# A change to a kernel

A Trainium2 kernel in raw Bass. Each change is traced through the code before it is run; then its result is given, and at the end why.

## The inputs

The reference program's inputs, by name, type and shape:

~~~text
x: float32 [32, 512, 64, 64]
L0_conv_conv1_w: float32 [128, 512]
L0_conv_bn1_g: float32 [128]
L0_conv_bn1_b: float32 [128]
L0_conv_bn1_m: float32 [128]
L0_conv_bn1_v: float32 [128]
L0_conv_q_w: float32 [64, 128]
L0_conv_bnq_g: float32 [64]
L0_conv_bnq_b: float32 [64]
L0_conv_bnq_m: float32 [64]
L0_conv_bnq_v: float32 [64]
L0_conv_k_w: float32 [16, 128]
L0_conv_v_w: float32 [32, 128]
L0_conv_bnv_g: float32 [32]
L0_conv_bnv_b: float32 [32]
L0_conv_bnv_m: float32 [32]
L0_conv_bnv_v: float32 [32]
L0_conv_emb: float32 [16, 15, 15]
L0_conv_bn2_g: float32 [128]
L0_conv_bn2_b: float32 [128]
L0_conv_bn2_m: float32 [128]
L0_conv_bn2_v: float32 [128]
L0_conv_conv3_w: float32 [512, 128]
L0_conv_bn3_g: float32 [512]
L0_conv_bn3_b: float32 [512]
L0_conv_bn3_m: float32 [512]
L0_conv_bn3_v: float32 [512]
~~~

## The kernel

This version passes the check below.

~~~python
from contextlib import ExitStack
import concourse.bass as bass
from concourse import mybir
F32 = mybir.dt.float32
BF16 = mybir.dt.bfloat16
ALU = mybir.AluOpType
ACT = mybir.ActivationFunctionType
AX_X = mybir.AxisListType.X
P = 128
EPS = 1e-5
GROUPS = 32
R = 15
PAD = (R - 1) // 2
BY, BX = 8, 8
PIX = BY * BX
WY, WX = BY + R - 1, BX + R - 1
WIN = WY * WX
NT = 4
LASTW = WIN - (NT - 1) * P
NPART = 3
SPLIT = [(0, 0), (1, 0), (2, 0), (0, 1), (1, 1), (0, 2)]
CHUNK = 1024
STAT_STEPS = [4, 5, 6, 7, 9, 10, 11, 12]
GN_AFTER = {13: "gmean", 14: "gvar", 15: "bias1"}
ROWS = 2
PARTS = BY // ROWS
POOL_TILES = [1, 2, 4, 5, 7, 8, 10, 11, 13]
VECTOR_PART = 1
WGEN_AT = [0, 3, 6, 9]
def front_order():
    return ["c0", "c1", "q0", "k0", "c2", "q1", "k1", "c3", "q2", "k2", "q3", "k3"]
def lambda_order(with_stats):
    order = []
    for i in range(16):
        if i < 15:
            order += [f"w{i + 1}.{part}" for part in range(PARTS)]
        if with_stats and i in GN_AFTER:
            order.append(GN_AFTER[i])
    return order
LEAD = [f"w0.{part}" for part in range(PARTS)] + ["cl"]
LEAD_AT = {13: 1, 14: 1, 15: 3}
def output_order(with_lead):
    order, lead = [], list(LEAD)
    for n in range(16):
        order.append(f"o{n // 4}.{n % 4}")
        for _ in range(LEAD_AT.get(n, 0) if with_lead else 0):
            order.append(lead.pop(0))
    return order
def lambda_block(nc, x, w1, bn1, wq, bnq, wk, wv, bnv, emb, bn2, w3, bn3, out):
    B, C, H, W = x.shape
    N = H * W
    CT = C // P
    MID = w1.shape[0]
    QC = wq.shape[0]
    DK = wk.shape[0]
    DV = wv.shape[0]
    HEADS = QC // DK
    KV = DV + DK
    NCH = N // CHUNK
    HALF = 512
    NBY, NXB = H // BY, W // BX
    XQ = 2
    NQ = NXB // XQ
    NBLK = NBY * XQ
    UNITS = NQ * NT
    assert MID == P and HEADS * DV == P and DV == 32 and NCH == 4 and CT == 4 and NQ == 4
    XM = (H + 2 * PAD + BY - 1) // BY
    WPAD = W + 2 * PAD
    PT = N // P
    CPG = C // GROUPS
    KC = LASTW + DK
    ECOLS = WX + BX
    EOFF = BX * WY
    xv = x.rearrange("b (c p) h w -> b p c (h w)", p=P)
    ov = out.rearrange("b (c p) h w -> b p c (h w)", p=P)
    ctx = ExitStack()
    with ctx:
        def sb(name, shape, dt=F32):
            return ctx.enter_context(nc.sbuf_tensor(name, shape, dt))
        def sem(name):
            return ctx.enter_context(nc.semaphore(name))
        X = sb("X", [P, NCH, CT, CHUNK])
        region = sb("region", [P, 2 * NBLK * HEADS * PIX])
        Q = sb("Q", [len(SPLIT) * DK, HEADS, N], BF16)
        h2 = sb("h2", [P, N])
        V = sb("V", [P, NT, NXB, NBY * DV])
        vX = sb("vX", [W, BY, XM, DV])
        vD = nc.dram_tensor("v_windows", (WPAD, WY, NBY * DV), F32, kind="Internal").ap()
        vS = sb("vS", [P, PT, DV])
        kS = sb("kS", [P, PT, DK])
        T = sb("T", [P, CHUNK])
        w1T = sb("w1T", [P, CT, MID])
        w1e = sb("w1e", [P, CT, MID])
        w3T = sb("w3T", [P, CT, P])
        wqT = sb("wqT", [P, QC])
        wkvT = sb("wkvT", [P, KV])
        grp = sb("grp", [P, P])
        ident = sb("ident", [P, P])
        qD = nc.dram_tensor("q_parts", (QC, NPART, N), BF16, kind="Internal").ap()
        Epad = sb("Epad", [len(SPLIT) * DK, ECOLS * WY], BF16)
        Elast = sb("Elast", [len(SPLIT) * DK, PIX, P], BF16)
        vbias = sb("vbias", [P, DV])
        st = sb("st", [P, CT, 2 * NCH, 6])
        mv = sb("mv", [P, CT, 2])
        par = sb("par", [P, 4, 8])
        psc = sb("psc", [P, 8])
        pbi = sb("pbi", [P, 8])
        g8 = sb("g8", [P, 4, 8])
        gmean = sb("gmean", [P, CT])
        gtmp = sb("gtmp", [P, CT])
        gve = sb("gve", [P, CT])
        gvar = sb("gvar", [P, CT])
        gsq = sb("gsq", [P, CT])
        rstd = sb("rstd", [P, CT])
        bnew = sb("bnew", [P, CT])
        rcur = sb("rcur", [P, CT])
        r1cur = sb("r1cur", [P, CT])
        bcur = sb("bcur", [P, CT])
        nb1 = sb("nb1", [P, 1])
        kst = sb("kst", [P, PT])
        clS = sb("clS", [DK, DV])
        Wt = region[:, :].rearrange("p (u b n) -> p u b n", u=2, n=HEADS * PIX)
        h1 = region[:, 0:2 * CHUNK].rearrange("p (u n) -> p u n", u=2)
        q0 = region[0:QC, 2 * CHUNK:2 * CHUNK + N // 2].bitcast(BF16)
        q12 = region[QC:2 * QC, 2 * CHUNK:2 * CHUNK + N].bitcast(BF16).rearrange("p (a n) -> p a n", a=2)
        r1 = region[QC:2 * QC, 2 * CHUNK + N:4 * CHUNK + N].rearrange("p (u n) -> p u n", u=2)
        Qv = Q[:, :, :].rearrange("p h (yb yo xb xo) -> p h xb yb yo xo", yo=BY, xb=NXB, xo=BX)
        h2v = h2[:, :].rearrange("p (y x) -> p y x", x=W)
        Vv = V[:, :, :, :].rearrange("p t xb (yb v) -> p t xb yb v", v=DV)
        o = 0
        w1r = region[:, o:o + C]; o += C
        w3r = region[:, o:o + CT * P].rearrange("p (t n) -> p t n", t=CT); o += CT * P
        wqr = region[0:QC, o:o + MID]; o += MID
        wkvr = region[0:KV, o:o + MID]; o += MID
        vbb = region[0:DV, o:o + P]; o += P
        NE = len(SPLIT) * DK
        RR = R * R
        emb6 = region[0:NE, o:o + RR]; o += RR
        eres = region[0:NE, o:o + RR]; o += RR
        epart = [region[0:NE, o + 128 * a:o + 128 * a + 128].bitcast(BF16)[:, 0:RR] for a in range(NPART)]
        o += NPART * 128
        dlt = region[0:NE, o:o + DK]; o += DK
        Esel = region[0:NE, o:o + 128].bitcast(BF16)[:, 0:RR]; o += 128
        ring = [ctx.enter_context(nc.psum_tensor(f"ring{i}", [P, CHUNK], F32)) for i in range(3)]
        acc = [ctx.enter_context(nc.psum_tensor(f"acc{i}", [P, HALF], F32)) for i in range(2)]
        setup_in = sem("setup_in")
        setup_dve = sem("setup_dve")
        setup_pool = sem("setup_pool")
        setup_act = sem("setup_act")
        setup_gp = sem("setup_gp")
        setup_scaled = sem("setup_scaled")
        setup_pe = sem("setup_pe")
        setup_edma = sem("setup_edma")
        setup_parts = sem("setup_parts")
        ring_full = [sem(f"ring_full{i}") for i in range(3)]
        x_in = [sem(f"x_in{j}") for j in range(NCH)]
        res_in = [sem(f"res_in{j}") for j in range(NCH)]
        out_done = [sem(f"out_done{j}") for j in range(NCH)]
        stats_ready = sem("stats_ready")
        gmean_ready = sem("gmean_ready")
        whole_sum = sem("whole_sum")
        half_sum = sem("half_sum")
        gvar_ready = sem("gvar_ready")
        sqrt_done = sem("sqrt_done")
        w1e_ready = sem("w1e_ready")
        nb1_ready = sem("nb1_ready")
        h1_ready = sem("h1_ready")
        qh_ready = sem("qh_ready")
        r1_ready = sem("r1_ready")
        qm_done = sem("qm_done")
        qparts_ready = sem("qparts_ready")
        q_in = sem("q_in")
        vs_ready = sem("vs_ready")
        vx_ready = sem("vx_ready")
        kmax_done = sem("kmax_done")
        kexp_done = sem("kexp_done")
        soft_ready = sem("soft_ready")
        cl_ready = sem("cl_ready")
        content_ready = sem("content_ready")
        q_out = sem("q_out")
        v_out = sem("v_out")
        v_in = sem("v_in")
        setup_vd = sem("setup_vd")
        setup_zero = sem("setup_zero")
        half_relu = sem("half_relu")
        pool_out = sem("pool_out")
        w_by_act = sem("w_by_act")
        w_by_dve = sem("w_by_dve")
        half_done = sem("half_done")
        h2_ready = sem("h2_ready")
        out_ready = sem("out_ready")
        dve_link = sem("dve_link")
        HEAD = 1
        N_VOUT = -(-WY // BY)
        VEC_TILES = [n for n in range(NCH * CT) if n not in POOL_TILES]
        W_ACT = (PARTS - 1) * UNITS + 1
        NPOOL, NVEC = len(POOL_TILES), len(VEC_TILES)
        GN_USES = ["gmean", "gvar", "bias1"]
        FRONT = front_order()
        LAM = lambda_order(True)
        LAM_END = lambda_order(False)
        OUT = output_order(True)
        OUT_END = output_order(False)
        FIRST = len(GN_USES + FRONT + LEAD)
        PER = len(LAM) + len(FRONT) + len(OUT)
        assert PER % 3 == 0
        class Uses:
            def __init__(self, order, start, it):
                self.order, self.it = order, it
                self.at = {name: n for n, (name, _b) in enumerate(order)}
                self.start = start
            def slot(self, name):
                return (self.start + self.at[name]) % 3
            def full(self, name):
                return self.it * (PER // 3) + (self.start + self.at[name]) // 3 + 1
            def before(self, name):
                n = self.at[name] - 3
                return self.order[n] if n >= 0 else None
        def moved(name, b):
            if name == "cl":
                return cl_ready, b + 1
            if name in GN_USES:
                return {"gmean": gmean_ready, "gvar": gvar_ready, "bias1": nb1_ready}[name], b + 1
            kind = name[0]
            if kind == "w":
                i, part = (int(a) for a in name[1:].split("."))
                if i == 0:
                    return w_by_act, b * W_ACT + part + 1
                if part == VECTOR_PART:
                    return w_by_dve, b * (UNITS - 1) + i
                before = part if part < VECTOR_PART else part - 1
                return w_by_act, b * W_ACT + (PARTS - 1) * i + before + 2
            if kind == "o":
                j, t = (int(a) for a in name[1:].split("."))
                n = j * CT + t
                if n in POOL_TILES:
                    return half_sum, b * NPOOL + HEAD + POOL_TILES.index(n) + 1
                return whole_sum, b * NVEC + HEAD + VEC_TILES.index(n) + 1
            return {"c": h1_ready, "q": r1_ready, "k": vs_ready}[kind], b * NCH + int(name[1]) + 1
        def images(order, b):
            return [(name, b) for name in order]
        def uses_before_loop():
            return Uses(images(GN_USES + FRONT + LEAD, 0), 0, 0)
        def uses_in_loop(b):
            order = [(name, b + 1 if name in GN_USES else b) for name in LAM] + images(FRONT, b + 1)
            return Uses(order + [(name, b + 1 if name in LEAD else b) for name in OUT], FIRST, b)
        def uses_after_loop():
            return Uses(images(LAM_END + OUT_END, B - 1), FIRST, B - 1)
        block = ctx.enter_context(nc.Block())
        @block.sync
        def _(sp):
            def load_x(b, j):
                sp.dma_start(X[:, j, :, :], xv[b, :, :, j * CHUNK:(j + 1) * CHUNK]).then_inc(x_in[j], 16)
            def store_q(b, j):
                sp.wait_ge(qparts_ready, b * NCH + j + 1)
                cols = slice(j * CHUNK, (j + 1) * CHUNK)
                sp.dma_start(qD[:, 0, cols], q0[:, cols]).then_inc(q_out, 16)
                sp.dma_start(qD[:, 1:NPART, cols], q12[:, :, cols]).then_inc(q_out, 16)
            def spread(b):
                sp.wait_ge(vx_ready, b * BY + BY)
                for a in range(0, WY, BY):
                    n = min(BY, WY - a)
                    sp.dma_start(vD[PAD:PAD + W, a:a + n, :],
                                 vX[:, 0:n, a // BY:a // BY + NBY, :].rearrange("x r m v -> x r (m v)"))\
                        .then_inc(v_out, 16)
                sp.wait_ge(q_out, b * (32 * NCH) + 32 * NCH)
                for g, (a, _e) in enumerate(SPLIT):
                    sp.dma_start(Q[g * DK:(g + 1) * DK, :, :],
                                 qD[:, a, :].rearrange("(h k) n -> k h n", k=DK)).then_inc(q_in, 16)
                sp.wait_ge(v_out, b * (16 * N_VOUT) + 16 * N_VOUT)
                row = NBY * DV
                for t in range(NT):
                    n = P if t < NT - 1 else LASTW
                    p0 = 0 if t < NT - 1 else DK
                    src = bass.AP(vD.tensor, t * P * row, [[row, n], [BX * WY * row, NXB], [1, row]])
                    sp.dma_start(V[p0:p0 + n, t, :, :], src).then_inc(v_in, 16)
            def during_lambda(b, last):
                if not last:
                    for j in range(NCH):
                        sp.wait_ge(out_done[j], b * (16 * CT) + HEAD)
                        load_x(b + 1, j)
            def during_output(b):
                for j in range(NCH):
                    for t in range(CT):
                        n = j * CT + t
                        if n in POOL_TILES:
                            sp.wait_ge(pool_out, b * NPOOL + HEAD + POOL_TILES.index(n) + 1)
                        else:
                            sp.wait_ge(out_ready, b * NVEC + VEC_TILES.index(n) + 1)
                        sp.dma_start(ov[b, :, t, j * CHUNK:(j + 1) * CHUNK],
                                     X[:, j, t, :]).then_inc(out_done[j], 16)
            def reload(b, j):
                sp.dma_start(X[:, j, :, :], xv[b, :, :, j * CHUNK:(j + 1) * CHUNK]).then_inc(res_in[j], 16)
            for j in range(NCH):
                sp.sem_inc(out_done[j], HEAD)
                load_x(0, j)
            sp.dma_start(w1r, w1).then_inc(setup_in, 16)
            sp.dma_start(w3r, w3.rearrange("(t p) c -> p t c", p=P)).then_inc(setup_in, 16)
            sp.dma_start(wqr, wq).then_inc(setup_in, 16)
            sp.dma_start(wkvr[0:DV, :], wv).then_inc(setup_in, 16)
            sp.dma_start(wkvr[DV:KV, :], wk).then_inc(setup_in, 16)
            for g in range(len(SPLIT)):
                sp.dma_start(emb6[g * DK:(g + 1) * DK, :], emb.rearrange("k a b -> k (a b)")).then_inc(setup_in, 16)
            sp.wait_ge(setup_pool, 1)
            for n, (bn, size) in enumerate([(bn1, MID), (bn2, P), (bnq, QC), (bnv, DV)]):
                for a in range(4):
                    sp.dma_start(par[0:size, a, n:n + 1],
                                 bn[a].rearrange("(p a) -> p a", a=1)).then_inc(setup_in, 16)
            for a in range(4):
                for t in range(CT):
                    sp.dma_start(par[:, a, 4 + t:5 + t],
                                 bn3[a][t * P:(t + 1) * P].rearrange("(p a) -> p a", a=1)).then_inc(setup_in, 16)
            sp.wait_ge(setup_parts, 3)
            for g, (_a, e) in enumerate(SPLIT):
                sp.dma_start(Esel[g * DK:(g + 1) * DK, :], epart[e][g * DK:(g + 1) * DK, :]).then_inc(setup_edma, 16)
            sp.wait_ge(setup_zero, 1)
            for x0 in (0, PAD + W):
                for a in range(0, WY, BY):
                    n = min(BY, WY - a)
                    sp.dma_start(vD[x0:x0 + PAD, a:a + n, :],
                                 vX[0:PAD, 0:n, 0:NBY, :].rearrange("x r m v -> x r (m v)")).then_inc(setup_vd, 16)
            sp.wait_ge(setup_vd, 2 * N_VOUT * 16)
            for j in range(NCH):
                store_q(0, j)
            spread(0)
            with sp.Fori(0, B - 1) as b:
                u = uses_in_loop(b)
                during_lambda(b, False)
                for name in FRONT:
                    j = int(name[1])
                    if name[0] == "c":
                        sp.wait_ge(ring_full[u.slot(name)], u.full(name))
                        reload(b, j)
                    if name[0] == "k":
                        store_q(b + 1, j)
                spread(b + 1)
                during_output(b)
            e = B - 1
            during_lambda(e, True)
            for j in range(NCH):
                sp.wait_ge(out_done[j], e * (16 * CT) + HEAD)
                reload(e, j)
            during_output(e)
            for j in range(NCH):
                sp.wait_ge(out_done[j], B * 16 * CT + HEAD)
        N_SETUP_IN = 16 * (5 + len(SPLIT) + 16 + 4 * CT)
        @block.tensor
        def _(pe):
            def take(u, name):
                s = u.slot(name)
                prior = u.before(name)
                if prior:
                    pe.wait_ge(*moved(*prior))
                return ring[s], ring_full[s]
            def gn_product(u, b, name):
                if name == "gmean":
                    pe.wait_ge(stats_ready, b * 2 + 1)
                    dst, full = take(u, name)
                    nc.tensor.matmul(dst[:, 0:CT], grp[:, :], mv[:, :, 0], start=True, stop=True).then_inc(full, 1)
                elif name == "gvar":
                    pe.wait_ge(stats_ready, b * 2 + 2)
                    dst, full = take(u, name)
                    nc.tensor.matmul(dst[:, 0:CT], grp[:, :], gve[:, :], start=True, stop=True).then_inc(full, 1)
                else:
                    pe.wait_ge(w1e_ready, b + 1)
                    dst, full = take(u, name)
                    for c in range(CT):
                        last = nc.tensor.matmul(dst[:, 0:1], w1e[:, c, :], gmean[:, c:c + 1],
                                                start=(c == 0), stop=(c == CT - 1))
                    last.then_inc(full, 1)
            def front(u, b):
                for name in FRONT:
                    kind, j = name[0], int(name[1])
                    if kind == "c":
                        if j == 0:
                            for i in range(NCH):
                                pe.wait_ge(x_in[i], b * 16 + 16)
                        dst, full = take(u, name)
                        for hh in range(CHUNK // HALF):
                            for c in range(CT):
                                last = nc.tensor.matmul(dst[:, hh * HALF:(hh + 1) * HALF], w1e[:, c, :],
                                                        X[:, j, c, hh * HALF:(hh + 1) * HALF],
                                                        start=(c == 0), stop=(c == CT - 1))
                        last.then_inc(full, 1)
                    elif kind == "q":
                        pe.wait_ge(h1_ready, b * NCH + j + 1)
                        dst, full = take(u, name)
                        for hh in range(CHUNK // HALF):
                            last = nc.tensor.matmul(dst[0:QC, hh * HALF:(hh + 1) * HALF], wqT[:, :],
                                                    h1[:, j % 2, hh * HALF:(hh + 1) * HALF], start=True, stop=True)
                        last.then_inc(full, 1)
                    else:
                        dst, full = take(u, name)
                        for i in range(CHUNK // P):
                            last = nc.tensor.matmul(dst[:, i * KV:(i + 1) * KV], h1[:, j % 2, i * P:(i + 1) * P],
                                                    wkvT[:, :], start=True, stop=True)
                        last.then_inc(full, 1)
            def weights(u, i, part):
                q, t = divmod(i, NT)
                dst, full = take(u, f"w{i}.{part}")
                n = HEADS * NBLK
                for k in range(ROWS * BX):
                    yo, xo = part * ROWS + k // BX, k % BX
                    if t < NT - 1:
                        e0 = EOFF + t * P - xo * WY - yo
                        lhsT = Epad[:, e0:e0 + P]
                    else:
                        lhsT = Elast[:, yo * BX + xo, :]
                    last = nc.tensor.matmul(dst[:, k * n:(k + 1) * n], lhsT,
                                            Qv[:, :, XQ * q:XQ * (q + 1), :, yo, xo],
                                            start=(k * n % HALF == 0), stop=True, skip_group_check=True)
                last.then_inc(full, 1)
            def lead(u, b, name):
                if name == "cl":
                    pe.wait_ge(soft_ready, b * NCH + NCH)
                    dst, full = take(u, name)
                    for i in range(PT):
                        last = nc.tensor.matmul(dst[0:DK, 0:DV], kS[:, i, :], vS[:, i, :],
                                                start=(i == 0), stop=(i == PT - 1))
                    last.then_inc(full, 1)
                else:
                    if name == LEAD[0]:
                        pe.wait_ge(q_in, b * (16 * len(SPLIT)) + 16 * len(SPLIT))
                    weights(u, 0, LEAD.index(name))
            def lam(u, b, with_stats):
                pe.wait_ge(cl_ready, b + 1)
                pe.wait_ge(v_in, b * (16 * NT) + 16 * NT)
                for i in range(UNITS):
                    q, t = divmod(i, NT)
                    k = P if t < NT - 1 else KC
                    pe.wait_ge(w_by_act, b * W_ACT + (PARTS - 1) * (i + 1) + 1)
                    if i:
                        pe.wait_ge(w_by_dve, b * (UNITS - 1) + i)
                    if i == NT - 1:
                        pe.wait_ge(content_ready, b + 1)
                    for blk in range(NBLK):
                        if i < UNITS - 1 and blk in WGEN_AT:
                            weights(u, i + 1, WGEN_AT.index(blk))
                        xbi, yb = divmod(blk, NBY)
                        if t == 0 and yb == 0:
                            pe.wait_ge(h2_ready, b * NXB + HEAD + max(XQ * (q - 1) + xbi + 1, 0))
                        for h in range(HEADS):
                            last = nc.tensor.matmul(acc[xbi][h * DV:(h + 1) * DV, yb * PIX:(yb + 1) * PIX],
                                                    Vv[0:k, t, XQ * q + xbi, yb, :],
                                                    Wt[0:k, (i + 1) % 2, blk, h * PIX:(h + 1) * PIX],
                                                    start=(t == 0 and yb == 0), stop=(t == NT - 1),
                                                    skip_group_check=True)
                        if yb == NBY - 1:
                            last.then_inc(half_done, 1)
                    if with_stats and i in GN_AFTER:
                        gn_product(u, b + 1, GN_AFTER[i])
            def output(u, b, order):
                pe.wait_ge(h2_ready, b * NXB + HEAD + NXB)
                for name in order:
                    if name in LEAD:
                        lead(u, b + 1, name)
                        continue
                    j, t = (int(a) for a in name[1:].split("."))
                    dst, full = take(u, name)
                    for hh in range(CHUNK // HALF):
                        n0 = j * CHUNK + hh * HALF
                        last = nc.tensor.matmul(dst[:, hh * HALF:(hh + 1) * HALF], w3T[:, t, :],
                                                h2[:, n0:n0 + HALF], start=True, stop=True)
                    last.then_inc(full, 1)
            pe.wait_ge(setup_scaled, 1)
            pe.wait_ge(setup_pool, 3)
            for c in range(CT):
                nc.tensor.matmul(ring[0][:, c * P:(c + 1) * P], w1r[:, c * P:(c + 1) * P], ident[:, :],
                                 start=True, stop=True)
            for t in range(CT):
                nc.tensor.matmul(ring[0][:, HALF + t * P:HALF + (t + 1) * P], w3r[:, t, :], ident[:, :],
                                 start=True, stop=True)
            nc.tensor.matmul(ring[1][:, 0:QC], wqr, ident[0:QC, 0:QC], start=True, stop=True)
            nc.tensor.matmul(ring[1][:, QC:QC + KV], wkvr, ident[0:KV, 0:KV], start=True, stop=True)
            nc.tensor.matmul(ring[1][:, P:P + DV], vbb, ident[0:DV, 0:DV], start=True, stop=True).then_inc(setup_pe, 1)
            u = uses_before_loop()
            for name in GN_USES:
                gn_product(u, 0, name)
            front(u, 0)
            for name in LEAD:
                lead(u, 0, name)
            with pe.Fori(0, B - 1) as b:
                u = uses_in_loop(b)
                lam(u, b, True)
                front(u, b + 1)
                output(u, b, OUT)
            u = uses_after_loop()
            lam(u, B - 1, False)
            output(u, B - 1, OUT_END)
        def move_weights(engine_copy, u, i, part):
            m = P if i % NT < NT - 1 else KC
            n = ROWS * BX
            src = ring[u.slot(f"w{i}.{part}")][0:m, :].rearrange("m (k h b) -> m h b k", k=n, h=HEADS)
            dst = Wt[0:m, (i + 1) % 2, :, :].rearrange("m b (h y k) -> m h b y k", h=HEADS, k=n)[:, :, :, part, :]
            return engine_copy(dst, src)
        @block.scalar
        def _(act):
            def full(u, name):
                act.wait_ge(ring_full[u.slot(name)], u.full(name))
                return ring[u.slot(name)]
            def sqrt_of_var(b):
                act.wait_ge(gvar_ready, b + 1)
                nc.scalar.activation(gsq[:, :], gvar[:, :], ACT.Sqrt).then_inc(sqrt_done, 1)
            def front(u, b):
                for name in FRONT:
                    kind, j = name[0], int(name[1])
                    if kind == "c":
                        if j == 0:
                            act.wait_ge(nb1_ready, b + 1)
                        if j >= 2:
                            act.wait_ge(ring_full[u.slot(f"k{j - 2}")], u.full(f"k{j - 2}"))
                        src = full(u, name)
                        nc.scalar.activation(h1[:, j % 2, :], src[:, :], ACT.Relu, bias=nb1[:, 0:1])\
                            .then_inc(h1_ready, 1)
                    elif kind == "q":
                        src = full(u, name)
                        nc.scalar.activation(q0[:, j * CHUNK:(j + 1) * CHUNK], src[0:QC, :], ACT.Identity,
                                             bias=pbi[0:QC, 2:3]).then_inc(qh_ready, 1)
                    else:
                        act.wait_ge(r1_ready, b * NCH + j + 1)
                        nc.scalar.copy(q12[:, 0, j * CHUNK:(j + 1) * CHUNK], r1[:, j % 2, :]).then_inc(qm_done, 1)
                        if j:
                            softmax_exp(b, j - 1)
                act.wait_ge(vs_ready, b * NCH + NCH)
                for r in range(BY):
                    m0 = 0 if r >= PAD else 1
                    y0 = m0 * BY + r - PAD
                    odd = y0 % 2
                    nc.scalar.copy(vX[:, r, m0:m0 + NBY, :],
                                   vS[W * odd:W * (odd + 1), y0 // 2:PT:BY // 2, :]).then_inc(vx_ready, 1)
                softmax_exp(b, NCH - 1)
            def softmax_exp(b, j):
                cols = slice(j * (CHUNK // P), (j + 1) * (CHUNK // P))
                act.wait_ge(kmax_done, b * NCH + j + 1)
                nc.scalar.activation(kS[:, cols, :], kS[:, cols, :], ACT.Exp).then_inc(kexp_done, 1)
            def lead(u, name):
                src = full(u, name)
                if name == "cl":
                    nc.scalar.copy(clS[:, :], src[0:DK, 0:DV]).then_inc(cl_ready, 1)
                else:
                    move_weights(nc.scalar.copy, u, 0, LEAD.index(name)).then_inc(w_by_act, 1)
            def lam(u, b, with_stats):
                act.wait_ge(pool_out, b * NPOOL + HEAD)
                def move(i):
                    for part in range(PARTS):
                        if part != VECTOR_PART:
                            full(u, f"w{i}.{part}")
                            move_weights(nc.scalar.copy, u, i, part).then_inc(w_by_act, 1)
                for i in range(UNITS):
                    if i < UNITS - 1:
                        move(i + 1)
                    q, t = divmod(i, NT)
                    if t == NT - 1:
                        for xbi in range(XQ):
                            act.wait_ge(half_done, b * (XQ * UNITS) + XQ * i + xbi + 1)
                            x0 = (q * XQ + xbi) * BX
                            nc.scalar.activation(h2v[:, :, x0:x0 + BX],
                                                 acc[xbi][:, :].rearrange("p (y x) -> p y x", x=BX), ACT.Relu,
                                                 bias=pbi[:, 1:2], scale=psc[:, 1:2]).then_inc(h2_ready, 1)
                    if with_stats and GN_AFTER.get(i) == "gvar":
                        sqrt_of_var(b + 1)
            def output(u, b, order):
                for name in order:
                    if name in LEAD:
                        lead(u, name)
                        continue
                    j, t = (int(a) for a in name[1:].split("."))
                    if j * CT + t in POOL_TILES:
                        i = POOL_TILES.index(j * CT + t)
                        act.wait_ge(half_sum, b * NPOOL + HEAD + i + 1)
                        nc.scalar.activation(h1[:, i % 2, :], h1[:, i % 2, :], ACT.Relu,
                                             bias=bcur[:, t:t + 1]).then_inc(half_relu, 1)
            act.sem_inc(h2_ready, HEAD)
            act.wait_ge(setup_dve, 1)
            nc.scalar.activation(psc[:, :], par[:, 3, :], ACT.Sqrt).then_inc(setup_act, 1)
            sqrt_of_var(0)
            act.wait_ge(setup_vd, 2 * N_VOUT * 16)
            u = uses_before_loop()
            front(u, 0)
            for name in LEAD:
                lead(u, name)
            with act.Fori(0, B - 1) as b:
                u = uses_in_loop(b)
                lam(u, b, True)
                front(u, b + 1)
                output(u, b, OUT)
            u = uses_after_loop()
            lam(u, B - 1, False)
            output(u, B - 1, OUT_END)
        @block.vector
        def _(dve):
            class Chain:
                def __init__(self, base):
                    self.base, self.n = base, 0
                def __call__(self, ins):
                    self.n += 1
                    ins.then_inc(dve_link, 1)
                    dve.wait_ge(dve_link, self.base + self.n)
            def full(u, name):
                dve.wait_ge(ring_full[u.slot(name)], u.full(name))
                return ring[u.slot(name)]
            def stats_part(b, n):
                j, hh = divmod(n, 2)
                if hh == 0:
                    dve.wait_ge(x_in[j], b * 16 + 16)
                for c in range(CT):
                    last = nc.vector.bn_stats(st[:, c, n, :], X[:, j, c, hh * HALF:(hh + 1) * HALF])
                return last
            def newton(chain, v, r, t):
                chain(nc.vector.tensor_tensor(t, r, r, ALU.mult))
                chain(nc.vector.tensor_tensor(t, t, v, ALU.mult))
                chain(nc.vector.tensor_scalar(t, t, -0.5, 1.5, ALU.mult, ALU.add))
                chain(nc.vector.tensor_tensor(r, r, t, ALU.mult))
            def gn_aggregate(chain, b, last):
                chain(last)
                nc.vector.memset(gtmp[:, :], 0.0)
                for c in range(CT):
                    done = nc.vector.bn_aggr(mv[:, c, :], st[:, c, :, :].rearrange("p a s -> p (a s)"))
                done.then_inc(stats_ready, 1)
            def gn_mean(chain, u, b):
                src = full(u, "gmean")
                nc.vector.tensor_copy(gmean[:, :], src[:, 0:CT]).then_inc(gmean_ready, 1)
                dve.wait_ge(gmean_ready, b + 1)
                chain(nc.vector.tensor_tensor(gtmp[:, :], mv[:, :, 0], gmean[:, :], ALU.subtract))
                chain(nc.vector.tensor_tensor(gtmp[:, :], gtmp[:, :], gtmp[:, :], ALU.mult))
                nc.vector.tensor_tensor(gve[:, :], gtmp[:, :], mv[:, :, 1], ALU.add).then_inc(stats_ready, 1)
            def gn_var(chain, u, b):
                src = full(u, "gvar")
                nc.vector.tensor_scalar(gvar[:, :], src[:, 0:CT], EPS, None, ALU.add).then_inc(gvar_ready, 1)
                dve.wait_ge(sqrt_done, b + 1)
                chain(nc.vector.reciprocal(rstd[:, :], gsq[:, :]))
                newton(chain, gvar[:, :], rstd[:, :], gtmp[:, :])
                for c in range(CT):
                    last = nc.vector.tensor_scalar(w1e[:, c, :], w1T[:, c, :], rstd[:, c:c + 1], None, ALU.mult)
                last.then_inc(w1e_ready, 1)
                chain(nc.vector.tensor_tensor(gtmp[:, :], gmean[:, :], rstd[:, :], ALU.mult))
                chain(nc.vector.tensor_tensor(bnew[:, :], pbi[:, 4:8], gtmp[:, :], ALU.subtract))
            def gn_bias(u, b):
                src = full(u, "bias1")
                nc.vector.tensor_tensor(nb1[:, :], pbi[:, 0:1], src[:, 0:1], ALU.subtract).then_inc(nb1_ready, 1)
            def keep_for_output(chain):
                chain(nc.vector.tensor_copy(rcur[:, :], rstd[:, :]))
                chain(nc.vector.tensor_scalar(r1cur[:, :], rstd[:, :], 1.0, None, ALU.add))
                chain(nc.vector.tensor_copy(bcur[:, :], bnew[:, :]))
            def front(chain, u, b):
                for name in FRONT:
                    kind, j = name[0], int(name[1])
                    if kind == "q":
                        src = full(u, name)
                        dve.wait_ge(qh_ready, b * NCH + j + 1)
                        if j >= 2:
                            dve.wait_ge(qparts_ready, b * NCH + j - 1)
                        nc.vector.scalar_tensor_tensor(r1[:, j % 2, :], src[0:QC, :], pbi[0:QC, 2:3],
                                                       q0[:, j * CHUNK:(j + 1) * CHUNK],
                                                       ALU.add, ALU.subtract).then_inc(r1_ready, 1)
                    elif kind == "k":
                        src = full(u, name)
                        n = CHUNK // P
                        kv = src[:, 0:n * KV].rearrange("p (n c) -> p n c", c=KV)
                        chain(nc.vector.tensor_copy(kS[:, j * n:(j + 1) * n, :], kv[:, :, DV:KV]))
                        nc.vector.tensor_tensor(vS[:, j * n:(j + 1) * n, :], kv[:, :, 0:DV],
                                                vbias[:, :].unsqueeze(1).to_broadcast([P, n, DV]),
                                                ALU.add).then_inc(vs_ready, 1)
                        softmax_max(chain, j)
                        if j:
                            softmax_sum(chain, b, j - 1)
                softmax_sum(chain, b, NCH - 1)
            def k_chunk(j):
                n = CHUNK // P
                k, m = kS[:, j * n:(j + 1) * n, :], kst[:, j * n:(j + 1) * n]
                return k, m, m.unsqueeze(2).to_broadcast([P, n, DK])
            def softmax_max(chain, j):
                k, m, spread = k_chunk(j)
                chain(nc.vector.reduce_max(m, k, AX_X))
                nc.vector.tensor_tensor(k, k, spread, ALU.subtract).then_inc(kmax_done, 1)
            def softmax_sum(chain, b, j):
                k, m, spread = k_chunk(j)
                dve.wait_ge(kexp_done, b * NCH + j + 1)
                chain(nc.vector.reduce_sum(m, k, AX_X))
                chain(nc.vector.reciprocal(m, m))
                nc.vector.tensor_tensor(k, k, spread, ALU.mult).then_inc(soft_ready, 1)
            def lam(chain, u, b, with_stats):
                def move(i):
                    full(u, f"w{i}.{VECTOR_PART}")
                    move_weights(nc.vector.tensor_copy, u, i, VECTOR_PART).then_inc(w_by_dve, 1)
                dve.wait_ge(pool_out, b * NPOOL + HEAD)
                for i in range(UNITS):
                    if i < UNITS - 1:
                        move(i + 1)
                    if with_stats and i in STAT_STEPS:
                        n = STAT_STEPS.index(i)
                        last = stats_part(b + 1, n)
                        if n == len(STAT_STEPS) - 1:
                            gn_aggregate(chain, b + 1, last)
                    if with_stats:
                        if GN_AFTER.get(i) == "gmean":
                            gn_mean(chain, u, b + 1)
                        if GN_AFTER.get(i) == "gvar":
                            gn_var(chain, u, b + 1)
                        if GN_AFTER.get(i) == "bias1":
                            gn_bias(u, b + 1)
            def output(u, b):
                for n in range(NCH * CT):
                    j, t = divmod(n, CT)
                    if t == 0:
                        dve.wait_ge(res_in[j], b * 16 + 16)
                    src = full(u, f"o{j}.{t}")
                    if n in POOL_TILES:
                        i = POOL_TILES.index(n)
                        if i >= 2:
                            dve.wait_ge(pool_out, b * NPOOL + HEAD + i - 1)
                        nc.vector.scalar_tensor_tensor(h1[:, i % 2, :], X[:, j, t, :], rcur[:, t:t + 1],
                                                       src[:, :], ALU.mult, ALU.add).then_inc(half_sum, 1)
                    else:
                        i = VEC_TILES.index(n)
                        if i:
                            dve.wait_ge(out_ready, b * NVEC + i)
                        nc.vector.scalar_tensor_tensor(T[:, :], X[:, j, t, :], r1cur[:, t:t + 1], src[:, :],
                                                       ALU.mult, ALU.add).then_inc(whole_sum, 1)
                        dve.wait_ge(whole_sum, b * NVEC + HEAD + i + 1)
                        nc.vector.scalar_tensor_tensor(X[:, j, t, :], T[:, :], bcur[:, t:t + 1], X[:, j, t, :],
                                                       ALU.add, ALU.max).then_inc(out_ready, 1)
                dve.wait_ge(out_ready, b * NVEC + NVEC)
                dve.wait_ge(half_relu, b * NPOOL + NPOOL)
            dve.sem_inc(whole_sum, HEAD)
            dve.sem_inc(half_sum, HEAD)
            chain = Chain(0)
            nc.vector.memset(vX[:, :, :, :], 0.0).then_inc(setup_zero, 1)
            chain(nc.vector.memset(Epad[:, :], 0.0))
            chain(nc.vector.memset(Elast[:, :, :], 0.0))
            dve.wait_ge(setup_in, N_SETUP_IN)
            g, be, m, v = (par[:, a, :] for a in range(4))
            nc.vector.tensor_scalar(v, v, EPS, None, ALU.add).then_inc(setup_dve, 1)
            dve.wait_ge(setup_act, 1)
            chain(nc.vector.reciprocal(g8[:, 0, :], psc[:, :]))
            newton(chain, v, g8[:, 0, :], g8[:, 1, :])
            chain(nc.vector.tensor_tensor(psc[:, :], g8[:, 0, :], g, ALU.mult))
            chain(nc.vector.tensor_tensor(g8[:, 2, :], m, psc[:, :], ALU.mult))
            chain(nc.vector.tensor_tensor(pbi[:, :], be, g8[:, 2, :], ALU.subtract))
            chain(nc.vector.tensor_scalar(w1r, w1r, psc[:, 0:1], None, ALU.mult))
            for t in range(CT):
                nc.vector.tensor_scalar(w3r[:, t, :], w3r[:, t, :], psc[:, 4 + t:5 + t], None, ALU.mult)
            nc.vector.tensor_scalar(wqr, wqr, psc[0:QC, 2:3], None, ALU.mult)
            chain(nc.vector.tensor_scalar(wkvr[0:DV, :], wkvr[0:DV, :], psc[0:DV, 3:4], None, ALU.mult))
            nc.vector.tensor_copy(vbb, pbi[0:DV, 3:4].to_broadcast([DV, P])).then_inc(setup_scaled, 1)
            chain(nc.vector.tensor_copy(epart[0], emb6))
            chain(nc.vector.tensor_tensor(eres, emb6, epart[0], ALU.subtract))
            nc.vector.tensor_copy(epart[1], eres).then_inc(setup_parts, 1)
            dve.wait_ge(setup_parts, 1)
            nc.vector.tensor_tensor(epart[2], eres, epart[1], ALU.subtract).then_inc(setup_parts, 2)
            dve.wait_ge(setup_pe, 1)
            nc.vector.tensor_copy(w1T[:, :, :].rearrange("p c n -> p (c n)"), ring[0][:, 0:HALF])
            nc.vector.tensor_copy(w3T[:, :, :].rearrange("p c n -> p (c n)"), ring[0][:, HALF:2 * HALF])
            nc.vector.tensor_copy(wqT[:, :], ring[1][:, 0:QC])
            nc.vector.tensor_copy(wkvT[:, :], ring[1][:, QC:QC + KV])
            chain(nc.vector.tensor_copy(vbias[:, :], ring[1][:, P:P + DV]))
            dve.wait_ge(setup_edma, 16 * len(SPLIT))
            chain(nc.vector.tensor_copy(Epad[:, EOFF:EOFF + R * WY].rearrange("p (b a) -> p b a", a=WY)[:, :, 0:R],
                                        Esel.rearrange("p (a b) -> p b a", a=R)))
            dve.wait_ge(setup_pool, 4)
            for yo in range(BY):
                for xo in range(BX):
                    e0 = EOFF + (NT - 1) * P - xo * WY - yo
                    nc.vector.tensor_copy(Elast[:, yo * BX + xo, DK:KC], Epad[:, e0:e0 + LASTW])
            chain(nc.vector.tensor_copy(Elast[:, :, 0:DK], dlt.unsqueeze(1).to_broadcast([NE, PIX, DK])))
            u = uses_before_loop()
            for n in range(8):
                last = stats_part(0, n)
            gn_aggregate(chain, 0, last)
            gn_mean(chain, u, 0)
            gn_var(chain, u, 0)
            gn_bias(u, 0)
            keep_for_output(chain)
            front(chain, u, 0)
            pre = chain.n
            LOOP_LINKS = 29
            with dve.Fori(0, B - 1) as b:
                chain = Chain(b * LOOP_LINKS + pre)
                u = uses_in_loop(b)
                lam(chain, u, b, True)
                front(chain, u, b + 1)
                output(u, b)
                keep_for_output(chain)
                assert chain.n == LOOP_LINKS, chain.n
            chain = Chain((B - 1) * LOOP_LINKS + pre)
            u = uses_after_loop()
            lam(chain, u, B - 1, False)
            output(u, B - 1)
        @block.gpsimd
        def _(pool):
            nc.gpsimd.memset(par[:, :, :], 1.0).then_inc(setup_pool, 1)
            nc.gpsimd.memset(ident[:, :], 0.0).then_inc(setup_pool, 1)
            pool.wait_ge(setup_pool, 2)
            nc.gpsimd.affine_select(out=ident[:, :], in_=ident[:, :], compare_op=ALU.not_equal, fill=1.0, base=0,
                                    pattern=[[-1, P]], channel_multiplier=1).then_inc(setup_pool, 1)
            nc.gpsimd.memset(dlt, 0.0).then_inc(setup_gp, 1)
            n = 1
            for g in range(NPART):
                pool.wait_ge(setup_gp, n)
                nc.gpsimd.affine_select(out=dlt, in_=dlt, compare_op=ALU.not_equal, fill=1.0, base=-g * DK,
                                        pattern=[[-1, DK]], channel_multiplier=1).then_inc(setup_gp, 1)
                n += 1
            nc.gpsimd.memset(grp[:, :], 1.0 / CPG).then_inc(setup_gp, 1)
            n += 1
            gv = grp[:, :].rearrange("p (a c) -> p a c", c=CPG)
            pool.wait_ge(setup_gp, n)
            nc.gpsimd.affine_select(out=gv, in_=gv, compare_op=ALU.is_ge, fill=0.0, base=0,
                                    pattern=[[-CPG, P // CPG], [0, CPG]], channel_multiplier=1).then_inc(setup_gp, 1)
            n += 1
            pool.wait_ge(setup_gp, n)
            nc.gpsimd.affine_select(out=gv, in_=gv, compare_op=ALU.is_ge, fill=0.0, base=CPG - 1,
                                    pattern=[[CPG, P // CPG], [0, CPG]], channel_multiplier=-1).then_inc(setup_pool, 1)
            def split_q(b, outputs, after_content):
                pool.wait_ge(pool_out, outputs * NPOOL + HEAD)
                if after_content:
                    pool.wait_ge(content_ready, b)
                for j in range(NCH):
                    cols = slice(j * CHUNK, (j + 1) * CHUNK)
                    pool.wait_ge(qm_done, b * NCH + j + 1)
                    nc.gpsimd.tensor_tensor(q12[:, 1, cols], r1[:, j % 2, :], q12[:, 0, cols], ALU.subtract)\
                        .then_inc(qparts_ready, 1)
            def output(b, splits):
                pool.wait_ge(qparts_ready, splits * NCH)
                for i, n in enumerate(POOL_TILES):
                    j, t = divmod(n, CT)
                    pool.wait_ge(half_relu, b * NPOOL + i + 1)
                    nc.gpsimd.tensor_tensor(X[:, j, t, :], X[:, j, t, :], h1[:, i % 2, :], ALU.add)\
                        .then_inc(pool_out, 1)
            def content(b):
                pool.wait_ge(cl_ready, b + 1)
                nc.gpsimd.tensor_copy(V[0:DK, NT - 1, :, :].rearrange("k xb (yb v) -> k (xb yb) v", v=DV),
                                      clS[:, :].unsqueeze(1).to_broadcast([DK, NXB * NBY, DV]))\
                    .then_inc(content_ready, 1)
            pool.sem_inc(pool_out, HEAD)
            split_q(0, 0, False)
            pool.wait_ge(qparts_ready, NCH)
            content(0)
            with pool.Fori(0, B - 1) as b:
                split_q(b + 1, b, True)
                output(b, b + 2)
                pool.wait_ge(pool_out, b * NPOOL + NPOOL + HEAD)
                content(b + 1)
            output(B - 1, B)
_IN = ["x"] + ["L0_conv_" + n for n in (
    "conv1_w bn1_g bn1_b bn1_m bn1_v q_w bnq_g bnq_b bnq_m bnq_v k_w v_w bnv_g bnv_b bnv_m bnv_v emb "
    "bn2_g bn2_b bn2_m bn2_v conv3_w bn3_g bn3_b bn3_m bn3_v").split()]
def kernel(**inputs):
    import numpy as np
    import concourse.bacc as bacc
    from concourse.bass_utils import run_bass_kernel_spmd
    nc = bacc.Bacc("TRN2", target_bir_lowering=False, num_devices=1, dynamic_dma_scratch_size=1024)
    arrays, ap = {}, {}
    for name in _IN:
        a = np.ascontiguousarray(inputs[name])
        arrays[name + "_dram"] = a
        ap[name.replace("L0_conv_", "")] = nc.dram_tensor(name + "_dram", a.shape, mybir.dt.from_np(a.dtype),
                                                          kind="ExternalInput").ap()
    out = nc.dram_tensor("out_dram", inputs["x"].shape, F32, kind="ExternalOutput").ap()
    bn = {n: [ap[f"bn{n}_{a}"] for a in "gbmv"] for n in ("1", "2", "3", "q", "v")}
    lambda_block(nc, ap["x"], ap["conv1_w"], bn["1"], ap["q_w"], bn["q"], ap["k_w"], ap["v_w"], bn["v"],
                 ap["emb"], bn["2"], ap["conv3_w"], bn["3"], out)
    got = run_bass_kernel_spmd(nc, [arrays], core_ids=[0])
    return got.results[0]["out_dram"]
~~~

## The check

Each version is built for the chip and then run in the instruction-level simulator with its race detector on. The run must end, and the outputs must be finite and agree with the reference within bounds. A version can fail by a data race, a semaphore race, a deadlock, NaN or inf, wrong values, a read of memory that it has not written, or a refusal by the build. The simulator fills memory that was never written with NaN and refuses most reads of bytes that still belong to an earlier tile. The race detector takes semaphore waits and drains, with what follows from them, as order. Queue order serves between TensorE's matmuls and transposes, except in the row-tile case below; on another engine it does not order a compute instruction's write after an earlier compute instruction's read, whatever the distance. It also counts as data races, when nothing orders them, two engines on one PSUM bank and 32-partition quadrant, reads included; two matmuls from different row tiles of one tiling mode into one bank and quadrant; and two Pool instructions in which different Q7 cores both read or both write the same 16 partitions, the cores being counted from each operand's start partition. A wait on an engine's compute instruction covers its earlier compute instructions. Most reads of SBUF or PSUM bytes last written under another tensor's name are refused, padding included.

## Change 1, to the kernel above

~~~diff
--- before.py
+++ after.py
@@ -24,7 +24,9 @@
 GN_AFTER = {13: "gmean", 14: "gvar", 15: "bias1"}
 ROWS = 2
 PARTS = BY // ROWS
-POOL_TILES = [1, 2, 4, 5, 7, 8, 10, 11, 13]
+POOL_TILES = [1, 2, 4, 6, 8, 10, 12, 13]
+EXP_AFTER = 3
+SUM_AFTER = 1
 VECTOR_PART = 1
 WGEN_AT = [0, 3, 6, 9]
 def front_order():
@@ -38,7 +40,7 @@
             order.append(GN_AFTER[i])
     return order
 LEAD = [f"w0.{part}" for part in range(PARTS)] + ["cl"]
-LEAD_AT = {13: 1, 14: 1, 15: 3}
+LEAD_AT = {12: 1, 13: 1, 14: 1, 15: 2}
 def output_order(with_lead):
     order, lead = [], list(LEAD)
     for n in range(16):
@@ -119,6 +121,7 @@
         nb1 = sb("nb1", [P, 1])
         kst = sb("kst", [P, PT])
         clS = sb("clS", [DK, DV])
+        zeros = sb("zeros", [DK, DV])
         Wt = region[:, :].rearrange("p (u b n) -> p u b n", u=2, n=HEADS * PIX)
         h1 = region[:, 0:2 * CHUNK].rearrange("p (u n) -> p u n", u=2)
         q0 = region[0:QC, 2 * CHUNK:2 * CHUNK + N // 2].bitcast(BF16)
@@ -423,6 +426,7 @@
                         pe.wait_ge(q_in, b * (16 * len(SPLIT)) + 16 * len(SPLIT))
                     weights(u, 0, LEAD.index(name))
             def lam(u, b, with_stats):
+                pe.wait_ge(whole_sum, b * NVEC + HEAD)
                 pe.wait_ge(cl_ready, b + 1)
                 pe.wait_ge(v_in, b * (16 * NT) + 16 * NT)
                 for i in range(UNITS):
@@ -528,7 +532,8 @@
                     odd = y0 % 2
                     nc.scalar.copy(vX[:, r, m0:m0 + NBY, :],
                                    vS[W * odd:W * (odd + 1), y0 // 2:PT:BY // 2, :]).then_inc(vx_ready, 1)
-                softmax_exp(b, NCH - 1)
+                    if r == EXP_AFTER:
+                        softmax_exp(b, NCH - 1)
             def softmax_exp(b, j):
                 cols = slice(j * (CHUNK // P), (j + 1) * (CHUNK // P))
                 act.wait_ge(kmax_done, b * NCH + j + 1)
@@ -664,7 +669,6 @@
                         softmax_max(chain, j)
                         if j:
                             softmax_sum(chain, b, j - 1)
-                softmax_sum(chain, b, NCH - 1)
             def k_chunk(j):
                 n = CHUNK // P
                 k, m = kS[:, j * n:(j + 1) * n, :], kst[:, j * n:(j + 1) * n]
@@ -699,7 +703,7 @@
                             gn_var(chain, u, b + 1)
                         if GN_AFTER.get(i) == "bias1":
                             gn_bias(u, b + 1)
-            def output(u, b):
+            def output(chain, u, b, softmax):
                 for n in range(NCH * CT):
                     j, t = divmod(n, CT)
                     if t == 0:
@@ -720,6 +724,8 @@
                         dve.wait_ge(whole_sum, b * NVEC + HEAD + i + 1)
                         nc.vector.scalar_tensor_tensor(X[:, j, t, :], T[:, :], bcur[:, t:t + 1], X[:, j, t, :],
                                                        ALU.add, ALU.max).then_inc(out_ready, 1)
+                    if softmax and n == SUM_AFTER:
+                        softmax_sum(chain, b + 1, NCH - 1)
                 dve.wait_ge(out_ready, b * NVEC + NVEC)
                 dve.wait_ge(half_relu, b * NPOOL + NPOOL)
             dve.sem_inc(whole_sum, HEAD)
@@ -772,6 +778,7 @@
             gn_bias(u, 0)
             keep_for_output(chain)
             front(chain, u, 0)
+            softmax_sum(chain, 0, NCH - 1)
             pre = chain.n
             LOOP_LINKS = 29
             with dve.Fori(0, B - 1) as b:
@@ -779,13 +786,13 @@
                 u = uses_in_loop(b)
                 lam(chain, u, b, True)
                 front(chain, u, b + 1)
-                output(u, b)
+                output(chain, u, b, True)
                 keep_for_output(chain)
                 assert chain.n == LOOP_LINKS, chain.n
             chain = Chain((B - 1) * LOOP_LINKS + pre)
             u = uses_after_loop()
             lam(chain, u, B - 1, False)
-            output(u, B - 1)
+            output(chain, u, B - 1, False)
         @block.gpsimd
         def _(pool):
             nc.gpsimd.memset(par[:, :, :], 1.0).then_inc(setup_pool, 1)
@@ -801,7 +808,8 @@
                                         pattern=[[-1, DK]], channel_multiplier=1).then_inc(setup_gp, 1)
                 n += 1
             nc.gpsimd.memset(grp[:, :], 1.0 / CPG).then_inc(setup_gp, 1)
-            n += 1
+            nc.gpsimd.memset(zeros[:, :], 0.0).then_inc(setup_gp, 1)
+            n += 2
             gv = grp[:, :].rearrange("p (a c) -> p a c", c=CPG)
             pool.wait_ge(setup_gp, n)
             nc.gpsimd.affine_select(out=gv, in_=gv, compare_op=ALU.is_ge, fill=0.0, base=0,
@@ -828,9 +836,9 @@
                         .then_inc(pool_out, 1)
             def content(b):
                 pool.wait_ge(cl_ready, b + 1)
-                nc.gpsimd.tensor_copy(V[0:DK, NT - 1, :, :].rearrange("k xb (yb v) -> k (xb yb) v", v=DV),
-                                      clS[:, :].unsqueeze(1).to_broadcast([DK, NXB * NBY, DV]))\
-                    .then_inc(content_ready, 1)
+                spread, none = (a[:, :].unsqueeze(1).to_broadcast([DK, NXB * NBY, DV]) for a in (clS, zeros))
+                nc.gpsimd.tensor_tensor(V[0:DK, NT - 1, :, :].rearrange("k xb (yb v) -> k (xb yb) v", v=DV),
+                                        spread, none, ALU.add).then_inc(content_ready, 1)
             pool.sem_inc(pool_out, HEAD)
             split_q(0, 0, False)
             pool.wait_ge(qparts_ready, NCH)
~~~

### Trace

1. The diff in order.
 - `POOL_TILES` goes from 9 to 8 entries, so NPOOL = 8, NVEC = 8 and VEC_TILES = [0,3,5,7,9,11,14,15]. `EXP_AFTER` and `SUM_AFTER` are new.
 - `LEAD_AT` moves the lead uses of the three ring slots.
 - `zeros` [16,32] fp32 is added to SBUF.
 - PE `lam` gains `pe.wait_ge(whole_sum, b * NVEC + HEAD)`.
 - ACT runs the exp of chunk 3 after `vX` copy r = 3.
 - DVE `softmax_sum` of chunk 3 leaves `front`. It runs before the loop for image 0, and after n = 1 of `output` inside the loop.
 - Pool sets `zeros` to 0 (`setup_gp`, `n += 2`), and `content` becomes a `tensor_tensor` add.

2. Order lengths. `LEAD_AT` sums to 1+1+1+2 = 5, the length of LEAD, so every lead use is popped. LAM has 63 names, FRONT 12 and OUT 21. PER = 96, divisible by 3, and FIRST = 20, both as before.

3. Ring slots inside OUT. The tail is o10, o11, o12, w0.0, o13, w0.1, o14, w0.2, o15, w0.3, cl. Predecessors three back are: w0.0 after o10, o13 after o11, w0.1 after o12, o14 after w0.0, w0.2 after o13, o15 after w0.1, w0.3 after o14, cl after w0.2. `take` waits on `moved` for each. For o10 that is `half_sum` at b*8+1+6, index 5 in POOL_TILES. For w0.0 of image b+1 it is `w_by_act` at (b+1)*49+1, and one image makes 4+45 = 49 moves. The counts agree.

4. Across the loop edge `before` returns None for the first three uses: w1.0, w1.1 and w1.2. Does something else order them? The last three uses of OUT are now o15, w0.3 and cl; formerly they were w0.2, w0.3 and cl. `lam` waits on `w_by_act` for b*49+4 (all of w0) and on `cl_ready`, but neither covers o15. Tile 15 is VEC index 7, so its PSUM read posts `whole_sum` = b*8+1+8 = (b+1)*8+1. The added wait in the next `lam` asks for exactly that value. For b = 0 it asks for 1, met by `dve.sem_inc(whole_sum, HEAD)`; the pre-loop leads still end w0.2, w0.3, cl. All increments of `whole_sum` come from DVE in one sequence, and the value asked for is the full total so far. The slot of o15 is safe, including against a PSUM bank conflict.

5. Output tiles on DVE, ACT and Pool. Pool indices run 0..7 for n = 1,2,4,6,8,10,12,13. DVE at i = 2 waits for `pool_out` b*8+1+1, so Pool has finished with `h1[:, 0]` before reuse. At i = 7 (n = 13) it waits for b*8+1+6, tile index 5, the earlier user of `h1[:, 1]`. For T at VEC index i it waits for `out_ready` b*8+i, the previous read of T. SP picks the same semaphores by membership in POOL_TILES. The closing waits ask for 8 `out_ready` and 8 `half_relu` per image. These close.

6. Can the earlier w0.0 deadlock? PE w0.0 needs `q_in` of image b+1. SP runs `spread(b + 1)` before `during_output(b)`; spread needs `vx_ready` and `q_out`, both produced by front. ACT reaches w0.0 after the Relu of n = 12, which needs `half_sum` index 6. DVE posts that after Pool's index 4, and Pool needs only the Relu of index 4, earlier on ACT. PE's o14 waits for w0.0, which ACT moves without needing o14. No cycle is found.

7. Does the earlier move of w0 overwrite live data? w0 goes to `Wt` u = 1, columns 4096..8191, which overlays the upper part of `q12` and all of `r1`. PE's `q_in` wait follows `q_out`, which follows `qparts_ready`, so Pool and the q stores have finished. `h1` lies at 0..2047 in u = 0, which w1 overwrites; ACT and DVE wait for `pool_out` b*8+1 before that. Closed.

8. Chunk 3 of the softmax. ACT waits for `kmax_done` b*4+4; DVE posts it in k3 before `softmax_sum(2)`, whose `kexp_done` ACT posts in its own k3 branch. After r = 3 ACT runs exp 3 and then four more copies, and `vx_ready` still totals 8. In `output` DVE waits for `kexp_done` (b+1)*4+4, and ACT's `front(b+1)` does not wait for DVE's output. `soft_ready` reaches (b+1)*4+4 with chunks 0..3 in order, and PE's cl waits for that total. No hang.

9. Hazards on `kst` and `kS`. The `reduce_sum` into `m` follows the subtract that read `m`, through `kmax_done`, ACT and `kexp_done`. The final multiply reads `m` with no chain of its own, but later chained `keep_for_output` instructions cover it before the next image. PE's read of `kS` in cl precedes the next overwrite, because DVE then waits on `ring_full` of k0, a later PE instruction. Closed.

10. Chain count. `softmax_sum` contributes two chained links wherever it stands. Inside the loop it moved from front to output, so 29 still holds. Before the loop it is called before `pre = chain.n`. After the loop it is skipped, correctly, since no next image exists.

11. `zeros`. `setup_gp` is 4 after `dlt` and its three selects; n = 4. The memsets of `grp` and `zeros` make 6, `n += 2` gives 6, and the wait asks for 6. The next select makes 7, with n = 7. So `zeros` is complete, in its own name, before `content`. The 16×32 range is fully written, and clS is fully written by ACT's copy.

12. The new `tensor_tensor` has fp32 SBUF operands, all starting at partition 0, output [16, 64, 32], and two inputs broadcast by a zero middle step. The Trainium skill's GPSIMD engine reference puts two-input elementwise work within the engine, slower than VectorE, and PSUM is not involved. Core 0 alone covers partitions 0..15. `output` uses core 0 on 0..15 of X, and `split_q` touches only 64..127, so no two cores share a group. `split_q` also still waits on `content_ready`. Adding zero preserves the value.

13. Space, in bytes per partition, with H = W = 64, C = 512, DK = 16. X 65536, region 32768, Q 32768, h2 16384, V 32768, vX 10240, vS 4096, kS 2048, T 4096, w1T, w1e and w3T 6144, wqT and wkvT 448, grp and ident 1024, Epad 1320, Elast 16384 sum to 226024. The small tensors up to clS add 1668: 227692. With `zeros` it is 227820. The SBUF page of the Trainium skill gives 224 KiB = 229376; less the 1024 scratch requested, 228352. That leaves at most 532 bytes. Padding each tensor to 32 bytes costs about 212 and still leaves at most 320. A 64-byte padding would cost 660 and overflow, but no printed line shows one. A small risk remains.

14. Weighing. No ordering or count fault was found. The riskiest access is PE's w1.0 writing the slot that o15 used; the `whole_sum` wait closes it. The remaining doubt is the tight SBUF total. The forecast is a pass.

Verdict before the run: it passes the check (chance of passing: 88 in 100).

### Result

The version passed the check.

## Why change 1 passed

A near version failed with a data race:

~~~text
PsumBankConflict: PSUM bank conflict (core 0): PE WRITE(ring2) and the earlier DVE READ(ring2) both use PSUM bank 4, partitions 0-31, and nothing orders them: the earlier instruction is DVE instruction #308 and engine PE is only synchronized with DVE instructions through #306.
[cut]
~~~

From that version to this one:

~~~diff
--- before.py
+++ after.py
@@ -427,4 +427,5 @@
                     weights(u, 0, LEAD.index(name))
             def lam(u, b, with_stats):
+                pe.wait_ge(whole_sum, b * NVEC + HEAD)
                 pe.wait_ge(cl_ready, b + 1)
                 pe.wait_ge(v_in, b * (16 * NT) + 16 * NT)
~~~

The riskiest edit is `LEAD_AT = {12: 1, 13: 1, 14: 1, 15: 2}`. The last three ring uses of an image become tile 15, `w0.3` and `cl`; before, they were `w0.2`, `w0.3` and `cl`. `before` returns None for the first three uses of the next order, so `take` adds no wait there. The opening `w_by_act` and `cl_ready` waits in `lam` do not cover DVE's read of tile 15.

Tile 15 sits at position 20 + 63 + 12 + 18 = 113, so slot 2. `w1.0`, at position 20, also has slot 2. DVE reads tile 15 and posts `whole_sum` up to (b+1)*8+1. The added `pe.wait_ge(whole_sum, b * NVEC + HEAD)` asks for that value in the next image.

The near version lacks only this line, and its message names `ring2`, a PE write and an earlier DVE read. Likely the pair is `w1.0` and tile 15. PE was synchronized through #306, which fits tile 14's `whole_sum` instruction (`w0.3` waits for it), with #308 tile 15's. The message supplies the rule: two engines on one bank and one quadrant need order. The PSUM skill page says the chip does not arbitrate such collisions.

The trace in hindsight. The forecast was right, and step 4 decided it: it found the unguarded `w1.0` and closed it with the right wait.

Step 12 is false in "so no two cores share a group". Pool cores count from the operand's start partition, so `split_q` at 64..127 uses core 0 on 64..79, where `output` on X uses core 4. `pool.wait_ge(qparts_ready, splits * NCH)` and the `pool_out` wait in `split_q` order them.

Step 9 is false for image 0 in "later chained keep_for_output instructions cover it": there `softmax_sum` follows `keep_for_output`, and `chain(last)` in the loop's `gn_aggregate` covers it.

Step 13's padding was a guess; the pass settles that the kernel fits.

To carry over. When uses of rotating PSUM slots are reordered in a loop, list the last uses of one trip against the first of the next, and check that a wait covers the reader of each, especially where the per-use wait is skipped at the trip edge.
